# A change to a kernel

A Trainium2 kernel in Tile for eight cores. Each change is traced through the code before it is run; then its result is given, and at the end why.

## The inputs

From the reference program:

~~~python
kernel_name = 'mk_flamingo_gated_d2_seqx_r8_11a623'
~~~

The reference program's inputs, by name, type and shape, before any split over the cores:

~~~text
x: bfloat16 [16, 128, 128]
ctx_1024: bfloat16 [16, 128, 128]
g_xattn: bfloat16 [2]
g_ffn: bfloat16 [2]
L0_xattn_Wq: bfloat16 [128, 128]
L0_xattn_bq: bfloat16 [128]
L0_xattn_Wk: bfloat16 [128, 128]
L0_xattn_bk: bfloat16 [128]
L0_xattn_Wv: bfloat16 [128, 128]
L0_xattn_bv: bfloat16 [128]
L0_xattn_Wo: bfloat16 [128, 128]
L0_xattn_bo: bfloat16 [128]
L0_ffn_router_w: bfloat16 [128, 8]
L0_ffn_router_b: bfloat16 [8]
L0_ffn_w1: bfloat16 [8, 128, 1024]
L0_ffn_w2: bfloat16 [8, 512, 128]
L1_xattn_w_q: bfloat16 [128, 128]
L1_xattn_w_k: bfloat16 [128, 128]
L1_xattn_w_v: bfloat16 [128, 128]
L1_xattn_w_o: bfloat16 [128, 128]
L1_ffn_W1: bfloat16 [8, 128, 512]
L1_ffn_b1: bfloat16 [8, 512]
L1_ffn_W2: bfloat16 [8, 512, 128]
L1_ffn_b2: bfloat16 [8, 128]
~~~

## The kernel

This version passes the check below. Parts that the changes do not touch are left out, as marked.

~~~python
from concourse import mybir
from concourse.ap import AP
from concourse.bass import MemoryType
F32 = mybir.dt.float32
BF16 = mybir.dt.bfloat16
I32 = mybir.dt.int32
ACTF = mybir.ActivationFunctionType
ALU = mybir.AluOpType
AX = mybir.AxisListType
class _P:
    def __init__(self, dt):
        self.dt, self.bank = dt, None
    def __getitem__(self, k):
        return _L(self, (("g", k),))
class _L:
    def __init__(self, p, ch):
        self.p, self.ch = p, ch
    def __getitem__(self, k):
        return _L(self.p, self.ch + (("g", k),))
    def __getattr__(self, n):
        if n.startswith("__"):
            raise AttributeError(n)
        return lambda *a, **kw: _L(self.p, self.ch + (("m", n, a, kw),))
    def on(self, banks):
        a = banks[self.p.bank][self.p.dt]
        for c in self.ch:
            a = a[c[1]] if c[0] == "g" else getattr(a, c[1])(*c[2], **c[3])
        return a
def kw_pow(a):
    return ALU.pow in [x for x in a if isinstance(x, ALU)]
_ALT = [49, 56, 65, 76, 78, 79, 83, 88, 91, 97, 99, 102, 121, 138, 151, 155, 157, 182, 197, 199, 202, 280, 297, 384, 394, 398, 493, 589, 590, 594, 616, 637, 666, 668, 676, 682]
_ORDER = [
    3, 33, 0, 32, 48, 34, 4, 43, 5, 35, 45, 44, 6, 47, 36, 46, 40, 2, 38, 41, 7, 42, 1, 8,
    37, 9, 50, 39, 10, 51, 54, 63, 55, 60, 107, 11, 52, 58, 56, 64, 61, 53, 67, 59, 12, 62, 57, 68,
    70, 13, 65, 71, 69, 168, 76, 175, 66, 14, 72, 77, 80, 73, 49, 81, 15, 74, 75, 78, 104, 83, 16, 90,
    86, 121, 79, 82, 108, 17, 91, 84, 85, 87, 136, 18, 88, 96, 122, 103, 89, 97, 105, 19, 106, 92, 123, 125,
    100, 20, 101, 93, 94, 102, 21, 95, 109, 138, 22, 119, 99, 120, 23, 128, 129, 130, 110, 131, 24, 124, 132, 137,
    133, 98, 134, 135, 25, 139, 111, 169, 112, 176, 113, 177, 114, 170, 379, 383, 143, 178, 115, 171, 179, 116, 380, 117,
    144, 118, 140, 381, 182, 384, 382, 126, 385, 141, 145, 127, 172, 142, 386, 187, 389, 173, 387, 388, 399, 174, 390, 391,
    146, 188, 395, 392, 400, 164, 396, 401, 393, 183, 189, 394, 184, 402, 397, 403, 185, 437, 438, 404, 186, 398, 405, 406,
    407, 408, 409, 410, 411, 412, 413, 414, 193, 415, 416, 190, 417, 418, 419, 194, 420, 191, 421, 422, 423, 192, 424, 203,
    425, 426, 427, 195, 428, 199, 429, 430, 431, 432, 204, 433, 439, 440, 205, 441, 434, 442, 443, 444, 445, 446, 447, 448,
    435, 449, 450, 451, 452, 453, 454, 455, 436, 456, 457, 458, 459, 460, 147, 461, 462, 463, 26, 464, 148, 465, 466, 467,
    149, 468, 27, 472, 469, 473, 28, 477, 470, 29, 478, 196, 30, 471, 200, 31, 198, 474, 202, 197, 475, 201, 479, 181,
    476, 480, 180, 150, 154, 152, 481, 156, 241, 155, 482, 483, 484, 151, 485, 242, 153, 243, 157, 244, 245, 486, 487, 488,
    489, 165, 158, 490, 166, 246, 247, 159, 248, 249, 250, 491, 495, 167, 251, 252, 492, 253, 163, 496, 254, 255, 493, 256,
    161, 257, 258, 160, 497, 494, 510, 259, 162, 260, 498, 261, 262, 263, 264, 265, 503, 499, 511, 505, 501, 266, 267, 506,
    512, 502, 268, 269, 270, 271, 272, 206, 504, 207, 208, 209, 500, 210, 211, 212, 213, 513, 214, 215, 273, 216, 217, 218,
    507, 219, 220, 221, 222, 223, 224, 508, 225, 226, 227, 228, 229, 509, 230, 231, 232, 233, 234, 235, 236, 514, 237, 274,
    238, 515, 516, 275, 239, 519, 537, 538, 541, 542, 545, 546, 549, 517, 518, 521, 522, 525, 526, 529, 530, 240, 535, 536,
    539, 540, 543, 544, 547, 533, 548, 520, 523, 524, 527, 528, 531, 532, 550, 276, 534, 277, 278, 552, 279, 281, 551, 280,
    282, 283, 284, 286, 287, 288, 285, 289, 553, 554, 555, 556, 557, 558, 559, 560, 561, 562, 563, 564, 565, 566, 567, 568,
    290, 291, 569, 292, 293, 570, 294, 571, 295, 299, 572, 296, 300, 573, 297, 301, 298, 314, 574, 302, 662, 309, 666, 303,
    315, 307, 310, 305, 304, 316, 308, 306, 317, 311, 663, 312, 667, 664, 313, 665, 318, 319, 668, 671, 320, 669, 672, 323,
    324, 670, 327, 328, 331, 332, 335, 336, 321, 322, 325, 725, 326, 329, 330, 333, 338, 334, 674, 341, 342, 345, 346, 349,
    350, 353, 354, 339, 340, 343, 678, 344, 347, 348, 351, 337, 352, 673, 675, 682, 679, 355, 677, 357, 358, 359, 360, 361,
    362, 363, 364, 676, 726, 356, 683, 365, 366, 367, 727, 368, 704, 684, 680, 685, 681, 686, 369, 370, 371, 372, 687, 688,
    689, 373, 690, 691, 692, 374, 693, 694, 695, 696, 697, 375, 698, 699, 700, 376, 701, 702, 705, 706, 707, 703, 377, 708,
    709, 710, 378, 711, 712, 713, 714, 715, 716, 575, 717, 718, 719, 579, 720, 721, 576, 722, 723, 728, 577, 580, 724, 578,
    729, 730, 731, 581, 584, 736, 582, 585, 737, 583, 738, 587, 586, 739, 591, 595, 588, 732, 596, 617, 649, 589, 590, 592,
    733, 593, 597, 598, 599, 600, 734, 594, 601, 602, 603, 604, 605, 735, 606, 607, 608, 609, 610, 611, 740, 612, 613, 614,
    615, 618, 619, 620, 616, 621, 622, 623, 624, 625, 626, 627, 628, 629, 741, 630, 631, 632, 633, 634, 635, 742, 636, 638,
    637, 639, 640, 641, 743, 643, 744, 642, 644, 645, 646, 650, 651, 652, 647, 648, 653, 654, 655, 656, 657, 658, 659, 745,
    746, 660, 661,
]
class _Rec:
    def __init__(self, nc, tc, banks, warm):
        self.nc, self.tc, self.banks, self.warm, self.ops = nc, tc, banks, warm, []
        self.shadow = banks[0]
        self.sec = "l0"
    def eng(self, name):
        rec = self
        class E:
            def __getattr__(s, m):
                return lambda *a, **kw: rec.add(name, m, a, kw)
        return E()
    def ap(self, x):
        return x.on({None: self.shadow}) if isinstance(x, _L) else x
    def key(self, x):
        if isinstance(x, _L):
            return x.p, 1
        if not isinstance(x, AP) or x.space != MemoryType.SB:
            return None, 0
        st = x.ap[0][0]
        idx = [x.offset % st]
        for s, n in x.ap[1:]:
            if s == 1 and n > 8:
                idx = [i + k for i in idx for k in list(range(0, n, 4)) + [n - 1]]
            elif s:
                idx = [i + s * k for i in idx for k in range(n)]
        m = 0
        u = 1 if st <= 64 else 4
        for i in set(i // u for i in idx):
            m |= 1 << i
        return x.name, m
    def add(self, e, m, a, kw):
        names = ["out", "in0", "in1", "in2", "in3", "in4"]
        allv = dict(zip(names, a))
        allv.update(kw)
        wr = [allv[k] for k in ("out", "accum_out") if allv.get(k) is not None]
        rd = [v for k, v in allv.items() if k not in ("out", "accum_out") and isinstance(v, (AP, _L))]
        if m == "matmul" and not kw.get("start", True):
            rd = rd + wr
        o = self.ap(wr[0])
# ... lines 105 to 111 left out
        alt = None
        if m in ("copy", "tensor_copy") and e in ("scalar", "vector"):
            alt = ("scalar", "copy", a, kw) if e == "vector" else ("vector", "tensor_copy", a, kw)
        elif m == "activation" and a[2] == ACTF.Relu and len(kw) == 0:
            alt = ("vector", "tensor_scalar", (a[0], a[1], 0.0, None, ALU.max), {})
        elif e == "vector" and not psum:
            ar = (ALU.mult, ALU.add, ALU.subtract)
            if m == "tensor_tensor" and a[3] in ar:
# ... lines 120 to 126 left out
    def push(self, e, fn, rd, wr, d, m):
        self.ops.append(dict(e=e, fn=fn, rd=[self.key(x) for x in rd], wr=[self.key(x) for x in wr], d=d, m=m, sec=self.sec, x=0.1))
    def res(self, v):
        return v.on(self.banks) if isinstance(v, _L) else v
    def cost(self, e, m, a, kw, o, n, rd):
        if m == "dma_start":
            return 0.37 if e == "sync" else 0.53
        sb = all(not isinstance(x, _L) for x in rd) and o.space == MemoryType.SB
        bf = sb and o.dtype == BF16 and all(self.ap(x).dtype == BF16 for x in rd[:1])
        ptr = sum(1 for x in rd[1:] if m == "tensor_scalar") * 0.06 + (0.06 if m == "scalar_tensor_tensor" and len(rd) > 2 else 0)
# ... lines 137 to 180 left out
    def deps(self):
        last = {}
        for i, o in enumerate(self.ops):
# ... lines 184 to 197 left out
            for k, m in o["rd"]:
                if k is not None:
                    last[k][1].append((i, m))
            for k, m in o["wr"]:
                if k is not None:
                    w, r = last[k]
                    last[k] = ([x for x in w if x[1] & ~m or x[0] == i] + [(i, m)], [x for x in r if x[1] & ~m or x[0] == i])
            dp.discard(i)
            o["dp"] = dp
    LEVEL = {"dma": 100.0}
    LAT = {"tensor": 0.2, "vector": 0.17, "scalar": 0.2, "gpsimd": 0.2, "sync": 0.0}
    def lat(self, j, i):
        a, b = self.ops[j], self.ops[i]
        if a["m"] == "dma_start":
            return 0.0
        if a["e"] == b["e"]:
            return 0.0 if a["e"] == "tensor" else 0.13 if a["m"] != "bcast" else 3.0
        return self.LAT[a["e"]]
    def schedule(self):
        ops = self.ops
        for i in _ALT:
            ops[i]["e"], ops[i]["d"], ops[i]["fn"] = ops[i]["alt"]
        self.deps()
        n = len(ops)
        succ = [[] for _ in ops]
        for i, o in enumerate(ops):
            for j in o["dp"]:
                succ[j].append(i)
        pr = [0.0] * n
        for i in range(n - 1, -1, -1):
# ... lines 228 to 232 left out
        for i in range(n):
            if not left[i]:
                cand.setdefault(ops[i]["e"], set()).add(i)
        free = {"tensor": 0.3, "vector": 0.3, "scalar": 1.6, "gpsimd": 1.2, "sync": 0.3}
# ... lines 237 to 245 left out
        def need(i):
            for k, m in ops[i]["wr"]:
                if isinstance(k, _P) and k.bank is None:
                    return k
            return None
        while len(order) < n:
# ... lines 252 to 254 left out
            s = max(free[ops[i]["e"]], ready[i])
            if need(i) is not None:
                s = max(s, fbt)
            o = ops[i]
            e = o["e"]
            k = need(i)
            if k is not None:
                b = min(fb, key=lambda b: bank_free[b])
                k.bank = b
# ... lines 264 to 270 left out
            if o["m"] == "matmul":
                sticky = {t for t in succ[i] if ops[t]["m"] == "matmul" and ops[t]["wr"] == o["wr"]}
            order.append(i)
            cand[e].discard(i)
            for p in set(k for k, m in o["rd"] + o["wr"] if isinstance(k, _P)):
                users[p] -= 1
                bank_free[p.bank] = max(bank_free[p.bank], f + 0.2)
                if not users[p]:
                    bank_own[p.bank] = None
            for t in succ[i]:
                ready[t] = max(ready[t], f + self.lat(i, t))
                left[t] -= 1
                if not left[t]:
                    cand.setdefault(ops[t]["e"], set()).add(t)
        self.order = order
        return max(o["f"] for o in ops)
    def emit(self):
        pe = 0.4
        with self.tc.manual_schedule():
            for i in self.order:
                o = self.ops[i]
                if o["e"] == "tensor":
                    self.warm(int((o["s"] - pe) * (1150 if pe < 5.2 else 1750)))
                    pe = o["f"]
                o["fn"]()
def input_shard_spec():
    sh = (("core_a", "core_b", "hbm"), None, None)
    return {"x": sh, "ctx_1024": sh}
def kernel(tc, ins, outs):
    nc = tc.nc
    out = outs[0]
    ins = {k: v[:] for k, v in ins.items()}
    with tc.sbuf_pool(name="cst", bufs=1) as cst, tc.psum_pool(name="ps", bufs=1) as psp:
        banks = []
        for i in range(8):
            t = psp.tile([128, 512], F32, name=f"bank{i}")
            banks.append({F32: t[:], BF16: t[:].bitcast(BF16)})
        ones_b = cst.tile([128, 128], BF16, name="ones_b")
        def warm(cols):
            while cols >= 20:
                n = min(128, cols)
                nc.tensor.matmul(banks[7][F32][:, 0:n], lhsT=ones_b[:, 0:128], rhs=ones_b[:, 0:n], start=True, stop=True)
                cols -= n
        rec = _Rec(nc, tc, banks[:7], warm)
        V, S, G, T, Q = (rec.eng(n) for n in ("vector", "scalar", "gpsimd", "tensor", "sync"))
        def C(shape, dt, name):
            return cst.tile(shape, dt, name=name)
        def ps(tag, dt=F32):
            return _P(dt)
# ... lines 320 to 322 left out
        WQ, WK, WV, WO, LQ, LK, LV, LO = range(8)
# ... lines 324 to 335 left out
        def D(out, in_, x=0.06):
            Q.dma_start(out=out, in_=in_)
            rec.ops[-1]["x"] = x
# ... lines 339 to 349 left out
        D(out=rw_b[:], in_=ins["L0_ffn_router_w"])
        D(out=rb_b[:], in_=ins["L0_ffn_router_b"].partition_broadcast(128))
        D(out=gates_b[:, 2:4], in_=ins["g_ffn"].partition_broadcast(128))
        for c in range(2):
            cs = slice(256 * c, 256 * c + 256)
            gs = slice(512 + 256 * c, 768 + 256 * c)
            D(out=w1[:, :, cs], in_=ins["L0_ffn_w1"][:, :, cs].rearrange("e k f -> k e f"), x=1.59)
            D(out=w1[:, :, gs], in_=ins["L0_ffn_w1"][:, :, gs].rearrange("e k f -> k e f"), x=1.59)
        for c in range(2):
            cs = slice(256 * c, 256 * c + 256)
            D(out=w2[:, c], in_=ins["L0_ffn_w2"][:, cs, :].rearrange("e (k c) d -> k e c d", c=2), x=1.59)
        for i in (LK, LQ, LV, LO):
            D(out=wnat[:, i, :], in_=ins[names[i]], x=0.18)
        for k in range(2):
            D(out=b1n[4 * k : 4 * k + 4, :], in_=ins["L1_ffn_b1"].rearrange("(e k) f -> k e f", k=2)[k])
            D(out=b2r[4 * k : 4 * k + 4, :], in_=ins["L1_ffn_b2"].rearrange("(e k) f -> k e f", k=2)[k])
        for c in range(2):
            cs = slice(256 * c, 256 * c + 256)
            D(out=W1[:, :, cs], in_=ins["L1_ffn_W1"][:, :, cs].rearrange("e k f -> k e f"), x=1.59)
        for c in range(2):
            cs = slice(256 * c, 256 * c + 256)
            D(out=W2[:, c], in_=ins["L1_ffn_W2"][:, cs, :].rearrange("e (k c) d -> k e c d", c=2), x=1.59)
        idp = C([128, 136], BF16, "idp")
        V.memset(idp[:], 0.0)
        half = C([128, 1], F32, "half")
        V.memset(half[:], -0.5)
        id_f = C([128, 128], F32, "id_f")
        V.memset(id_f[:], 0.0)
        m2z = [C([128, 128], BF16, f"m2z{j}") for j in range(2)]
        nmx = [C([128, 4, 32], BF16, f"nmx{j}") for j in range(2)]
        G.affine_select(out=idp[:, 0:128], in_=idp[:, 0:128], compare_op=ALU.not_equal, fill=1.0, base=0, pattern=[[-1, 128]], channel_multiplier=1)
        ioi = C([128, 8], I32, "ioi")
        G.iota(ioi[:], pattern=[[-1, 8]], base=8, channel_multiplier=1)
        rec.sec = "dma"
        G.dma_start(out=bcol[:, 2:3], in_=ins["L0_xattn_bv"].rearrange("(p o) -> p o", o=1))
        G.dma_start(out=bo_r[:], in_=ins["L0_xattn_bo"].rearrange("(o p) -> o p", o=1))
        G.dma_start(out=gates_b[:, 0:2], in_=ins["g_xattn"].partition_broadcast(128))
        rec.sec = "l0"
        G.affine_select(out=idp[:, 128:136], in_=idp[:, 128:136], compare_op=ALU.not_equal, fill=1.0, base=0, pattern=[[-1, 8]], channel_multiplier=1)
        id_b = idp[:, 0:128]
        win = AP(id_b.tensor, id_b.offset, [id_b.ap[0], (1, 128), (1, 8)])
        sel = C([128, 8], F32, "sel")
        V.tensor_scalar(ioi[:], ioi[:], 7, None, ALU.bitwise_and)
        V.tensor_scalar(sel[:], ioi[:], 0.0, 1.0 / 2048.0, ALU.is_equal, ALU.mult)
        id8 = C([128, 128, 8], BF16, "id8")
        V.memset(id8[:], 0.0)
        for t in (nmx[0], nmx[1], m2z[0], m2z[1]):
            V.memset(t[:], 0.0)
        ones_f = C([128, 128], F32, "ones_f")
        V.memset(ones_f[:], 1.0 / 128.0)
        st0 = {}
        def stats_a(src, name):
            st = C([128, 6], F32, name + "st")
            mv = C([128, 2], F32, name + "mv")
            rs = C([128, 1], F32, name + "rs")
            V.bn_stats(st[:], src)
            V.bn_aggr(mv[:], st[:])
            V.tensor_scalar(rs[:], mv[:, 1:2], 1e-5, None, ALU.add)
            return mv, rs
        def stats(src, name):
            mv, rs = stats_a(src, name)
            G.tensor_tensor(rs[:], rs[:], half[:], ALU.pow)
            return mv, rs
        xf = C([128, 2, 128], F32, "xf")
        S.copy(xf[:], x_b[:])
        st0[0] = stats(x_b[:, 0, :], "s00")
        p = ps("a1")
        for b in range(2):
            T.matmul(p[:, b : b + 1], lhsT=ctx_b[:, b, :], rhs=ones_b[:, 0:1], start=True, stop=True)
        csum = C([128, 2, 2], BF16, "csum")
        V.tensor_copy(csum[:, 0, :], p[:, 0:2])
        V.tensor_tensor(csum[:, 1, :], p[:, 0:2], csum[:, 0, :], ALU.subtract)
        wkT = C([128, 128], BF16, "wkT")
        p = ps("a0", BF16)
        T.transpose(p[:, 0:128], wnat[:, WK, :], id_b)
        S.copy(wkT[:], p[:, 0:128])
        ctxT = C([128, 2, 128], BF16, "ctxT")
        p = ps("b0", BF16)
        for b in range(2):
            T.transpose(p[:, b * 128 : b * 128 + 128], ctx_b[:, b, :], id_b)
        S.copy(ctxT[:], p[:, 0:256])
        st0[1] = stats(x_b[:, 1, :], "s01")
        wqm = C([128, 1], F32, "wqm")
# ... lines 433 to 448 left out
        A = C([128, 2, 8], F32, "A")
# ... lines 450 to 464 left out
        bo_p = ps("b0")
        T.matmul(pmv[0], lhsT=sB[:, 0, :], rhs=A[:, 0, :], start=False, stop=True, skip_group_check=True)
        V.tensor_copy(sB[:, 1, :], pq[:, 0:1].broadcast_to([128, 128]))
        rec.sec = "l0_0"
# ... lines 469 to 477 left out
        p = ps("b1", BF16)
        T.transpose(p[:, 0:128], wnat[:, WO, :], id_b)
        S.copy(woT[:], p[:, 0:128])
        rec.sec = "l0_1"
        T.matmul(pmv[1], lhsT=sB[:, 1, :], rhs=A[:, 1, :], start=False, stop=True, skip_group_check=True)
        rec.sec = "l0_0"
        S.activation(ew[0][:], pmv[0], ACTF.Exp, bias=nm[0][:], accum_out=es[0][:])
# ... lines 485 to 490 left out
        T.matmul(p[:, 0:128], lhsT=wnat[:, WV, :], rhs=woT[:], start=True, stop=True)
        S.copy(Mm[:], p[:, 0:128])
        for h in (slice(0, 4), slice(4, 8)):
            V.tensor_tensor(D2[0][:, :, h], win[:, :, h], ew[0][:, h].unsqueeze(1).broadcast_to([128, 128, 4]), ALU.mult)
        Vp = C([128, 2, 128], BF16, "Vp")
        p = ps("b1")
        for b in range(2):
            T.matmul(p[:, 128 * b : 128 * b + 128], lhsT=ctxT[:, b, :], rhs=Mm[:], start=True, stop=True)
        S.copy(Vp[:], p[:, 0:256])
        tg = C([128, 4], F32, "tg")
        S.activation(tg[:], gates_b[:], ACTF.Tanh)
        bvB = C([128, 128], BF16, "bvB")
        G.tensor_copy(bvB[:], bcol[:, 2:3].broadcast_to([128, 128]))
        T.matmul(bo_p[:, 0:128], lhsT=bvB[:], rhs=woT[:], start=True, stop=False)
        T.matmul(bo_p[:, 0:128], lhsT=ones_b[0:1, 0:128], rhs=bo_r[:], start=False, stop=True)
        G.affine_select(out=id_f[:], in_=id_f[:], compare_op=ALU.not_equal, fill=1.0, base=0, pattern=[[-1, 128]], channel_multiplier=1)
        G.affine_select(out=id8[:], in_=id8[:], compare_op=ALU.not_equal, fill=1.0, base=0, pattern=[[-1, 128], [0, 8]], channel_multiplier=1)
# ... lines 508 to 515 left out
        rec.sec = "l0_1"
        for h in (slice(0, 4), slice(4, 8)):
            V.tensor_tensor(D2[1][:, :, h], win[:, :, h], ew[1][:, h].unsqueeze(1).broadcast_to([128, 128, 4]), ALU.mult)
        rec.sec = "l0_0"
        rw_f = C([128, 8], F32, "rw_f")
        V.tensor_copy(rw_f[:], rw_b[:])
        p = ps("b1")
        T.matmul(p[:, 0:8], lhsT=ones_f[:], rhs=rw_f[:], start=True, stop=True)
        rwc = C([128, 8], F32, "rwc")
        V.tensor_tensor(rwc[:], rw_f[:], p[:, 0:8], ALU.subtract)
        V.tensor_tensor(er[0][:], er[0][:], tg[:, 0:1], ALU.mult)
        bo_t = C([128, 128], F32, "bo_t")
        S.activation(bo_t[:], bo_p[:, 0:128], ACTF.Identity, scale=tg[:, 0:1])
        V.tensor_tensor(xc[:, 0, :], bo_t[:], xf[:, 0, :], ALU.add)
        V.scalar_tensor_tensor(x1[0][:], pa[0][:, 0:128], er[0][:, 0:1], xc[:, 0, :], ALU.mult, ALU.add)
        rec.sec = "l0_1"
        for d in range(8):
            T.matmul(pa[1][:, 0:128], lhsT=D2[1][:, :, d], rhs=Vp[:, 1, :], start=(d == 0), stop=(d == 7))
        rb_f = C([128, 8], F32, "rb_f")
        V.tensor_copy(rb_f[:], rb_b[:])
        V.tensor_tensor(er[1][:], er[1][:], tg[:, 0:1], ALU.mult)
        V.tensor_tensor(xc[:, 1, :], bo_t[:], xf[:, 1, :], ALU.add)
        V.scalar_tensor_tensor(x1[1][:], pa[1][:, 0:128], er[1][:, 0:1], xc[:, 1, :], ALU.mult, ALU.add)
        def expand(z, mask, j, name):
            zm = C([128, 8, 128], BF16, f"{name}zm{j}")
            Dm = C([128, 128, 8], BF16, f"{name}D{j}")
            for h in range(2):
                sl = slice(4 * h, 4 * h + 4)
                V.tensor_tensor(Dm[:, :, sl], id8[:, :, sl], mask[:, sl].unsqueeze(1).broadcast_to([128, 128, 4]), ALU.mult)
                p = ps("x")
                T.matmul(p[:], lhsT=z[:], rhs=Dm[:, :, sl].rearrange("p t e -> p e t"), start=True, stop=True)
                for k in range(2):
                    o = zm[:, 4 * h + 2 * k : 4 * h + 2 * k + 2, :]
                    i = p[:, 256 * k : 256 * k + 256].rearrange("p (e t) -> p e t", e=2)
                    if k:
                        V.tensor_copy(o, i)
                    else:
                        S.copy(o, i)
            return zm, Dm
        def norm_bf(x, mv, rs, name):
            z = C([128, 128], BF16, name)
            nb = C([128, 1], F32, name + "b")
            V.tensor_scalar(nb[:], mv[:, 0:1], rs[:, 0:1], -1.0, ALU.mult, ALU.mult)
            S.activation(z[:], x[:], ACTF.Identity, bias=nb[:], scale=rs[:])
            return z
        def route(j):
            rec.sec = f"rt_{j}"
            x = x1[j]
            mv, rs = stats(x[:], f"s1{j}")
            p = ps(f"a{j}")
            T.transpose(p[:, 0:128], x[:], id_f[:])
            xTf = C([128, 128], F32, f"xTf{j}")
            S.copy(xTf[:], p[:, 0:128])
            p = ps(f"a{j}")
            T.matmul(p[:, 0:8], lhsT=xTf[:], rhs=rwc[:], start=True, stop=True)
            lg = C([128, 8], F32, f"lg{j}")
            V.scalar_tensor_tensor(lg[:], p[:, 0:8], rs[:, 0:1], rb_f[:], ALU.mult, ALU.add)
            nmx = C([128, 1], F32, f"nmx1{j}")
            V.tensor_reduce(nmx[:], lg[:], AX.X, ALU.max, negate=True)
            oh = C([128, 8], BF16, f"oh{j}")
            V.tensor_scalar(oh[:], lg[:], nmx[:, 0:1], 0.0, ALU.add, ALU.is_ge)
            z = norm_bf(x, mv, rs, f"n1{j}")
            zm, Dm = expand(z, oh[:], j, "f0")
            el = C([128, 8], F32, f"el{j}")
            sm = C([128, 1], F32, f"sm1{j}")
            S.activation(el[:], lg[:], ACTF.Exp, bias=nmx[:], accum_out=sm[:])
            V.reciprocal(sm[:], sm[:])
            V.tensor_scalar(sm[:], sm[:], tg[:, 2:3], 0.5, ALU.mult, ALU.mult)
            if str(j) in "":
                ohs = C([128, 8], F32, f"ohs{j}")
                V.tensor_scalar(ohs[:], oh[:], sm[:, 0:1], None, ALU.mult)
                sm = ohs
            return zm, Dm, sm
        def ffn0(j, zm, Dm, sm):
            u = C([128, 2, 2, 128], BF16, f"u0{j}")
            for c in range(2):
# ... lines 592 to 612 left out
            else:
                ys = C([128, 2, 512], BF16, f"ys0{j}")
                for h in range(2):
                    py = ps(f"b{j}")
                    for c in range(2):
                        for q in range(2):
                            T.matmul(py[:], lhsT=u[:, c, q, :], rhs=w2[:, c, 4 * h : 4 * h + 4, q, :], start=(c + q == 0), stop=(c + q == 2))
                    S.copy(ys[:, h, :], py[:])
                pm = ps(f"a{j}")
                for e in range(8):
                    T.matmul(pm[:, 0:128], lhsT=Dm[:, :, e], rhs=ys[:, e // 4, 128 * (e % 4) : 128 * (e % 4) + 128], start=(e == 0), stop=(e == 7))
                x = C([128, 128], F32, f"x2_{j}")
                V.scalar_tensor_tensor(x[:], pm[:, 0:128], sm[:, 0:1], x1[j][:], ALU.mult, ALU.add)
            return x
        lT = {}
        def attn_weights():
# ... lines 629 to 638 left out
            V.tensor_scalar(e4f[:], e4i[:], 0.0, None, ALU.is_equal)
            E4 = C([128, 4, 128], BF16, "E4")
            G.tensor_copy(E4[:], e4f[:].unsqueeze(2).broadcast_to([128, 4, 128]))
            lqm = C([128, 1], F32, "lqm")
            lqc = C([128, 128], BF16, "lqc")
# ... lines 644 to 646 left out
            for i, dt in ((LK, BF16), (LV, BF16), (LQ, BF16), (LO, F32)):
                t = C([128, 128], dt, f"lT{i}")
                p = ps("a1", BF16)
                T.transpose(p[:, 0:128], lqc[:] if i == LQ else wnat[:, i, :], id_b)
                S.copy(t[:], p[:, 0:128])
                lT[i] = t
            kT = C([128, 2, 128], BF16, "kT")
            p = ps("a1")
            T.matmul(p[:, 0:256], lhsT=lT[LK][:], rhs=ctxT[:], start=True, stop=True)
            S.copy(kT[:], p[:, 0:256])
            kT4 = C([128, 2, 4, 128], BF16, "kT4")
            for i in range(4):
# ... lines 659 to 662 left out
            for b in range(2):
                T.matmul(p[:, 128 * b : 128 * b + 128], lhsT=ctxT[:, b, :], rhs=lT[LV][:], start=True, stop=True)
            S.copy(va[:, :, :, 0:8], p[:, 0:256].rearrange("p (b h d) -> p b h d", b=2, d=8))
            return kT4, va, E4
        def attn(j, x, kT4, va, E4):
            rec.sec = f"aa_{j}"
            mv, rs = stats(x[:], f"s2{j}")
            p = ps(f"a{j}")
            T.transpose(p[:, 0:128], x[:], id_f[:])
            xT = C([128, 128], BF16, f"xT2{j}")
            S.copy(xT[:], p[:, 0:128])
            p = ps(f"a{j}")
            T.matmul(p[:, 0:128], lhsT=lT[LQ][:], rhs=xT[:], start=True, stop=True)
            qu = C([128, 128], BF16, f"qu{j}")
            S.copy(qu[:], p[:, 0:128])
            nmf = C([128, 4, 4], F32, f"nmf{j}")
            sc = C([128, 2, 4, 128], BF16, f"sc{j}")
            for g in range(4):
                r = slice(32 * g, 32 * g + 32)
                pS = ps("s")
                T.matmul(pS[:], lhsT=qu[r, :], rhs=kT4[r, j].rearrange("p i k -> p (i k)"), start=True, stop=True)
                if g >= 2:
                    S.copy(sc[:, g - 2].rearrange("p i k -> p (i k)"), pS[:])
                else:
                    V.tensor_reduce(nmf[:, g, :], pS[:].rearrange("p (i k) -> p i k", i=4), AX.X, ALU.max, negate=True)
            f1 = C([128, 2, 4, 64], BF16, f"scf1{j}")
            f2 = C([128, 2, 4, 32], BF16, f"scf2{j}")
            V.tensor_tensor(f1[:], sc[:, :, :, 0:64], sc[:, :, :, 64:128], ALU.max)
            V.tensor_tensor(f2[:], f1[:, :, :, 0:32], f1[:, :, :, 32:64], ALU.max)
            V.tensor_reduce(nmf[:, 2:4, :], f2[:], AX.X, ALU.max, negate=True)
            p = ps(f"a{j}")
            T.matmul(p[:, 0:128], lhsT=xT[:], rhs=lT[LQ][:], start=True, stop=True)
            qs = C([128, 128], BF16, f"qs{j}")
            V.tensor_scalar(qs[:], p[:, 0:128], rs[:, 0:1], None, ALU.mult)
            p = ps(f"a{j}", BF16)
            T.transpose(p[:, 0:128], qs[:], id_b)
            qT = C([128, 128], BF16, f"qT{j}")
            S.copy(qT[:], p[:, 0:128])
            V.tensor_scalar(nmx[j][:, :, 0:4], nmf[:], rs[:, 0:1], None, ALU.mult)
            p = ps("t", BF16)
            T.transpose(p[:, 0:128], nmx[j][:].rearrange("p g i -> p (g i)"), id_b)
            mT = C([128, 128], BF16, f"mT{j}")
            S.copy(mT[:], p[:, 0:128])
            rec.sec = f"ab_{j}"
            PT = C([128, 4, 4, 128], BF16, f"PT{j}")
            for h in range(2):
                pTs = [ps("s"), ps("s")]
                for i in range(4):
                    for g in (2 * h, 2 * h + 1):
                        r = slice(32 * g, 32 * g + 32)
                        o = pTs[g % 2][:, 128 * i : 128 * i + 128]
                        T.matmul(o, lhsT=E4[r, i, :], rhs=mT[r, :], start=True, stop=False)
                        T.matmul(o, lhsT=kT4[r, j, i, :], rhs=qT[r, :], start=False, stop=True)
                for g in (2 * h, 2 * h + 1):
                    S.activation(PT[:, g].rearrange("p i t -> p (i t)"), pTs[g % 2][:], ACTF.Exp)
            po = ps("o")
            for h in range(16):
                T.matmul(po[:, 16 * h : 16 * h + 9], lhsT=PT[:, h // 4, h % 4, :], rhs=va[:, j, h, :], start=True, stop=True)
            pov = po[:, 0:256].rearrange("p (h c) -> p h c", c=16)
            rec_ = C([128, 16], F32, f"rec{j}")
            V.reciprocal(rec_[:], pov[:, :, 8])
            on = C([128, 16, 8], F32, f"on{j}")
            V.tensor_tensor(on[:], pov[:, :, 0:8], rec_[:].unsqueeze(2).broadcast_to([128, 16, 8]), ALU.mult)
            p = ps("t")
            T.transpose(p[:, 0:128], on[:].rearrange("p h c -> p (h c)"), id_f[:])
            oT = C([128, 128], F32, f"oT{j}")
            S.copy(oT[:], p[:, 0:128])
            p = ps(f"a{j}")
            T.matmul(p[:, 0:128], lhsT=oT[:], rhs=lT[LO][:], start=True, stop=True)
            x3 = C([128, 128], F32, f"x3_{j}")
            V.scalar_tensor_tensor(x3[:], p[:, 0:128], tg[:, 1:2], x[:], ALU.mult, ALU.add)
            return x3
        b1p = {}
        cc1 = {}
        def ffn1_setup():
            rec.sec = "set_f"
            tri = C([128, 8, 10], I32, "tri")
            for k in range(2):
                G.iota(tri[:, 4 * k : 4 * k + 4, :], pattern=[[2, 4], [8, 5], [2, 2]], base=k - 17, channel_multiplier=0)
            thr = C([128, 8, 10], F32, "thr")
            tmk = C([128, 8, 10], F32, "tmk")
# ... lines 744 to 762 left out
        def ffn1(j, x):
            sgn, thr, tgh = cc1["sgn"], cc1["thr"], cc1["tgh"]
            rec.sec = f"fr_{j}"
            mv, rs = stats(x[:], f"s3{j}")
            a2 = C([128, 1], F32, f"a2{j}")
            V.tensor_tensor(a2[:], x[:, 0:1], x[:, 1:2], ALU.add)
            V.scalar_tensor_tensor(a2[:], mv[:, 0:1], -2.0, a2[:], ALU.mult, ALU.add)
            V.tensor_tensor(a2[:], a2[:], rs[:], ALU.mult)
            sw = C([128, 8, 10], F32, f"sw{j}")
            V.scalar_tensor_tensor(sw[:].rearrange("p e n -> p (e n)"), thr[:].rearrange("p e n -> p (e n)"), a2[:, 0:1], sgn[:], ALU.is_le, ALU.mult)
            m2p = m2z[j]
            m2 = m2p[:, 0:8]
            V.tensor_reduce(m2, sw[:], AX.X, ALU.add)
            z = norm_bf(x, mv, rs, f"n3{j}")
            p = ps(f"b{j}", BF16)
            T.transpose(p[:, 0:128], m2p[:], id_b)
            zm, Dm = expand(z, m2, j, "f1")
            mTt = C([128, 128], BF16, f"mTt{j}")
            S.copy(mTt[:], p[:, 0:128])
            rec.sec = f"fg_{j}"
            us = []
            for k in range(2):
                ph = ps(f"b{j}")
                for q in range(4):
                    col = 256 * (q // 2) + q % 2
                    o = ph[:, q * 128 : q * 128 + 128]
                    T.matmul(o, lhsT=b1p[k][:, col : col + 255 : 2], rhs=mTt[:], start=True, stop=False)
                    for e in range(4):
                        T.matmul(o, lhsT=W1[:, 2 * e + k, col : col + 255 : 2], rhs=zm[:, 4 * k + e, :], start=False, stop=(e == 3))
                u = C([128, 4, 128], BF16, f"u1{j}{k}")
                S.activation(u[:].rearrange("p q t -> p (q t)"), ph[:], ACTF.Relu)
                us.append(u)
            if str(j) in "1":
                mine = C([128, 128], BF16, f"mine{j}")
# ... lines 797 to 809 left out
            else:
                ys = C([128, 2, 512], BF16, f"ys1{j}")
                for k in range(2):
# ... lines 813 to 815 left out
                    if k:
                        V.tensor_copy(ys[:, k, 256:512], py[:, 256:512])
                        S.copy(ys[:, k, 0:256], py[:, 0:256])
                    else:
                        S.copy(ys[:, k, :], py[:])
                rec.sec = f"ft_{j}"
                pm = ps(f"a{j}")
                T.matmul(pm[:, 0:128], lhsT=mTt[:], rhs=b2r[:], start=True, stop=False)
                for k in range(2):
                    for e in range(4):
                        T.matmul(pm[:, 0:128], lhsT=Dm[:, :, 4 * k + e], rhs=ys[:, k, 128 * e : 128 * e + 128], start=False, stop=(k == 1 and e == 3))
                mine = C([128, 128], BF16, f"mine{j}")
                V.scalar_tensor_tensor(mine[:], pm[:, 0:128], tgh[:, 0:1], x[:], ALU.mult, ALU.add)
# ... lines 829 to 833 left out
        def bcast(j, mine):
            def go():
                if "c" not in st:
                    st["c"] = tc.collective(replica_groups=[list(range(8))], shared_outs=[every[0][:], every[1][:]], sems=2)
                    st["cc"] = st["c"].__enter__()
                st["cc"].remote_dma_broadcast_einops(every[j][:], mine[:], remote_sem=st["cc"].sems[j], repeat="R (q t) f -> S q R (t f)", sizes={"t": 2})
            rec.push("gpsimd", go, [mine[:]], [every[j][:]], 0.1, "bcast")
        def wait(j):
            def go():
                st["cc"].wait_inc(st["cc"].sems[j], 16, acquire=[every[j][:]])
                st["n"] = st.get("n", 0) + 1
                if st["n"] == 2:
                    st["c"].__exit__(None, None, None)
            rec.push("gpsimd", go, [every[j][:]], [every[j][:]], 0.1, "wait")
        def store(j):
            rec.push("sync", lambda: nc.sync.dma_start(out=outv[j], in_=every[j][:]), [every[j][:]], [], 0.4, "dma_start")
            rec.ops[-1]["x"] = 0.76
# ... lines 851 to 853 left out
        for j in range(2):
            x2 = ffn0(j, *route(j))
            x3.append(attn(j, x2, *aw))
        ms = []
        for j in range(2):
# ... lines 859 to 866 left out
~~~

## The check

Each version is built for the chip and then run in the instruction-level simulator with its race detector on. The run must end, and the outputs must be finite and agree with the reference within bounds. A version can fail by a data race, a semaphore race, a deadlock, NaN or inf, wrong values, a read of memory that it has not written, or a refusal by the build. The simulator fills memory that was never written with NaN and refuses most reads of bytes that still belong to an earlier tile. Tile gives a tile its slot at its first write; tiles of one tag take their slots in the order in which the code first writes them, while other ready work may be reordered; a deadlock over slots is found when the kernel is built.

## Change 1, to the kernel above

~~~diff
--- before.py
+++ after.py
@@ -28,40 +28,40 @@
         return a
 def kw_pow(a):
     return ALU.pow in [x for x in a if isinstance(x, ALU)]
-_ALT = [49, 56, 65, 76, 78, 79, 83, 88, 91, 97, 99, 102, 121, 138, 151, 155, 157, 182, 197, 199, 202, 280, 297, 384, 394, 398, 493, 589, 590, 594, 616, 637, 666, 668, 676, 682]
+_ALT = [58, 64, 78, 80, 81, 85, 99, 101, 104, 123, 126, 128, 138, 140, 150, 153, 155, 184, 187, 197, 201, 283, 300, 326, 390, 401, 526, 589, 591, 653, 675, 692, 694]
 _ORDER = [
-    3, 33, 0, 32, 48, 34, 4, 43, 5, 35, 45, 44, 6, 47, 36, 46, 40, 2, 38, 41, 7, 42, 1, 8,
-    37, 9, 50, 39, 10, 51, 54, 63, 55, 60, 107, 11, 52, 58, 56, 64, 61, 53, 67, 59, 12, 62, 57, 68,
-    70, 13, 65, 71, 69, 168, 76, 175, 66, 14, 72, 77, 80, 73, 49, 81, 15, 74, 75, 78, 104, 83, 16, 90,
-    86, 121, 79, 82, 108, 17, 91, 84, 85, 87, 136, 18, 88, 96, 122, 103, 89, 97, 105, 19, 106, 92, 123, 125,
-    100, 20, 101, 93, 94, 102, 21, 95, 109, 138, 22, 119, 99, 120, 23, 128, 129, 130, 110, 131, 24, 124, 132, 137,
-    133, 98, 134, 135, 25, 139, 111, 169, 112, 176, 113, 177, 114, 170, 379, 383, 143, 178, 115, 171, 179, 116, 380, 117,
-    144, 118, 140, 381, 182, 384, 382, 126, 385, 141, 145, 127, 172, 142, 386, 187, 389, 173, 387, 388, 399, 174, 390, 391,
-    146, 188, 395, 392, 400, 164, 396, 401, 393, 183, 189, 394, 184, 402, 397, 403, 185, 437, 438, 404, 186, 398, 405, 406,
-    407, 408, 409, 410, 411, 412, 413, 414, 193, 415, 416, 190, 417, 418, 419, 194, 420, 191, 421, 422, 423, 192, 424, 203,
-    425, 426, 427, 195, 428, 199, 429, 430, 431, 432, 204, 433, 439, 440, 205, 441, 434, 442, 443, 444, 445, 446, 447, 448,
-    435, 449, 450, 451, 452, 453, 454, 455, 436, 456, 457, 458, 459, 460, 147, 461, 462, 463, 26, 464, 148, 465, 466, 467,
-    149, 468, 27, 472, 469, 473, 28, 477, 470, 29, 478, 196, 30, 471, 200, 31, 198, 474, 202, 197, 475, 201, 479, 181,
-    476, 480, 180, 150, 154, 152, 481, 156, 241, 155, 482, 483, 484, 151, 485, 242, 153, 243, 157, 244, 245, 486, 487, 488,
-    489, 165, 158, 490, 166, 246, 247, 159, 248, 249, 250, 491, 495, 167, 251, 252, 492, 253, 163, 496, 254, 255, 493, 256,
-    161, 257, 258, 160, 497, 494, 510, 259, 162, 260, 498, 261, 262, 263, 264, 265, 503, 499, 511, 505, 501, 266, 267, 506,
-    512, 502, 268, 269, 270, 271, 272, 206, 504, 207, 208, 209, 500, 210, 211, 212, 213, 513, 214, 215, 273, 216, 217, 218,
-    507, 219, 220, 221, 222, 223, 224, 508, 225, 226, 227, 228, 229, 509, 230, 231, 232, 233, 234, 235, 236, 514, 237, 274,
-    238, 515, 516, 275, 239, 519, 537, 538, 541, 542, 545, 546, 549, 517, 518, 521, 522, 525, 526, 529, 530, 240, 535, 536,
-    539, 540, 543, 544, 547, 533, 548, 520, 523, 524, 527, 528, 531, 532, 550, 276, 534, 277, 278, 552, 279, 281, 551, 280,
-    282, 283, 284, 286, 287, 288, 285, 289, 553, 554, 555, 556, 557, 558, 559, 560, 561, 562, 563, 564, 565, 566, 567, 568,
-    290, 291, 569, 292, 293, 570, 294, 571, 295, 299, 572, 296, 300, 573, 297, 301, 298, 314, 574, 302, 662, 309, 666, 303,
-    315, 307, 310, 305, 304, 316, 308, 306, 317, 311, 663, 312, 667, 664, 313, 665, 318, 319, 668, 671, 320, 669, 672, 323,
-    324, 670, 327, 328, 331, 332, 335, 336, 321, 322, 325, 725, 326, 329, 330, 333, 338, 334, 674, 341, 342, 345, 346, 349,
-    350, 353, 354, 339, 340, 343, 678, 344, 347, 348, 351, 337, 352, 673, 675, 682, 679, 355, 677, 357, 358, 359, 360, 361,
-    362, 363, 364, 676, 726, 356, 683, 365, 366, 367, 727, 368, 704, 684, 680, 685, 681, 686, 369, 370, 371, 372, 687, 688,
-    689, 373, 690, 691, 692, 374, 693, 694, 695, 696, 697, 375, 698, 699, 700, 376, 701, 702, 705, 706, 707, 703, 377, 708,
-    709, 710, 378, 711, 712, 713, 714, 715, 716, 575, 717, 718, 719, 579, 720, 721, 576, 722, 723, 728, 577, 580, 724, 578,
-    729, 730, 731, 581, 584, 736, 582, 585, 737, 583, 738, 587, 586, 739, 591, 595, 588, 732, 596, 617, 649, 589, 590, 592,
-    733, 593, 597, 598, 599, 600, 734, 594, 601, 602, 603, 604, 605, 735, 606, 607, 608, 609, 610, 611, 740, 612, 613, 614,
-    615, 618, 619, 620, 616, 621, 622, 623, 624, 625, 626, 627, 628, 629, 741, 630, 631, 632, 633, 634, 635, 742, 636, 638,
-    637, 639, 640, 641, 743, 643, 744, 642, 644, 645, 646, 650, 651, 652, 647, 648, 653, 654, 655, 656, 657, 658, 659, 745,
-    746, 660, 661,
+    3, 32, 33, 0, 34, 50, 4, 43, 5, 37, 47, 45, 6, 44, 46, 1, 38, 7, 48, 49, 2, 8, 39, 9,
+    51, 52, 36, 35, 10, 53, 56, 41, 57, 40, 54, 109, 11, 42, 65, 60, 58, 62, 55, 69, 63, 12, 61, 59,
+    66, 70, 106, 13, 72, 67, 73, 71, 78, 171, 68, 14, 74, 79, 82, 75, 64, 83, 15, 76, 77, 80, 177, 85,
+    16, 170, 92, 179, 88, 123, 81, 110, 84, 17, 93, 181, 86, 180, 87, 89, 138, 18, 90, 98, 107, 108, 105, 91,
+    124, 99, 19, 127, 94, 125, 102, 20, 103, 95, 96, 104, 21, 97, 111, 140, 22, 121, 101, 122, 23, 130, 131, 132,
+    112, 133, 24, 134, 139, 135, 100, 136, 137, 25, 141, 128, 113, 114, 115, 116, 385, 389, 126, 172, 117, 118, 386, 178,
+    119, 145, 120, 173, 387, 390, 388, 129, 391, 146, 185, 189, 174, 147, 392, 184, 395, 190, 175, 393, 186, 396, 142, 394,
+    191, 187, 406, 397, 188, 402, 398, 400, 176, 407, 143, 403, 399, 408, 166, 195, 401, 192, 148, 144, 409, 405, 404, 410,
+    444, 445, 411, 196, 412, 193, 413, 414, 194, 415, 206, 416, 417, 418, 202, 419, 197, 420, 421, 422, 423, 207, 424, 425,
+    426, 208, 427, 428, 429, 430, 431, 432, 433, 434, 435, 436, 437, 438, 439, 440, 446, 447, 448, 441, 449, 450, 451, 452,
+    453, 454, 455, 442, 456, 457, 458, 459, 460, 461, 462, 443, 463, 464, 465, 466, 467, 149, 468, 469, 470, 471, 472, 26,
+    150, 473, 474, 475, 200, 27, 151, 203, 476, 198, 28, 484, 204, 477, 485, 29, 199, 479, 478, 201, 30, 480, 205, 31,
+    481, 182, 482, 183, 486, 483, 487, 152, 156, 154, 488, 158, 153, 209, 489, 490, 155, 491, 492, 160, 157, 210, 159, 493,
+    494, 161, 495, 496, 167, 168, 211, 497, 212, 213, 169, 214, 215, 163, 216, 217, 502, 498, 218, 165, 219, 220, 503, 221,
+    499, 222, 162, 223, 224, 500, 225, 164, 504, 517, 226, 501, 227, 505, 228, 229, 230, 231, 232, 508, 510, 512, 509, 506,
+    233, 234, 513, 235, 236, 237, 238, 239, 507, 240, 244, 511, 245, 246, 247, 248, 249, 250, 251, 241, 518, 252, 253, 254,
+    255, 521, 256, 257, 514, 519, 258, 522, 259, 520, 260, 261, 515, 262, 523, 263, 264, 265, 266, 516, 529, 530, 533, 527,
+    528, 531, 532, 535, 536, 539, 540, 534, 537, 538, 524, 541, 542, 267, 543, 268, 242, 269, 525, 270, 271, 272, 526, 273,
+    544, 274, 275, 243, 563, 564, 565, 566, 545, 546, 549, 550, 553, 276, 554, 557, 558, 547, 548, 551, 279, 561, 277, 280,
+    284, 278, 285, 552, 555, 556, 559, 560, 281, 562, 282, 286, 283, 287, 567, 568, 569, 570, 571, 572, 573, 288, 574, 575,
+    576, 577, 578, 289, 290, 579, 291, 292, 580, 293, 294, 295, 296, 581, 297, 582, 298, 302, 583, 299, 303, 300, 584, 304,
+    301, 317, 305, 673, 677, 312, 674, 308, 318, 306, 675, 313, 310, 309, 676, 319, 311, 307, 320, 314, 321, 315, 322, 682,
+    316, 323, 683, 678, 324, 327, 328, 331, 332, 335, 679, 336, 339, 340, 329, 330, 325, 680, 333, 334, 337, 343, 338, 341,
+    342, 326, 681, 344, 345, 346, 349, 350, 685, 353, 354, 357, 358, 363, 364, 365, 366, 347, 348, 351, 690, 352, 361, 355,
+    356, 359, 360, 684, 367, 368, 369, 370, 737, 686, 694, 688, 362, 371, 372, 373, 374, 691, 689, 687, 716, 375, 376, 377,
+    378, 695, 738, 696, 379, 697, 698, 699, 380, 700, 701, 702, 692, 703, 704, 381, 693, 705, 706, 717, 382, 718, 707, 739,
+    708, 709, 710, 383, 711, 712, 713, 384, 714, 719, 720, 721, 715, 722, 723, 585, 724, 589, 725, 726, 727, 728, 586, 729,
+    730, 731, 587, 732, 590, 733, 734, 588, 735, 740, 736, 741, 742, 591, 594, 743, 592, 595, 748, 593, 749, 597, 596, 750,
+    602, 606, 600, 598, 744, 628, 607, 603, 601, 599, 751, 604, 605, 608, 609, 610, 611, 745, 612, 613, 614, 615, 616, 617,
+    746, 618, 619, 620, 621, 622, 623, 747, 624, 625, 626, 629, 630, 752, 631, 627, 632, 633, 634, 635, 636, 753, 637, 638,
+    639, 640, 641, 642, 754, 643, 644, 645, 646, 647, 755, 649, 648, 650, 756, 651, 652, 654, 653, 655, 656, 657, 660, 661,
+    662, 658, 659, 663, 664, 665, 666, 667, 668, 669, 757, 670, 758, 671, 672,
 ]
 class _Rec:
     def __init__(self, nc, tc, banks, warm):
@@ -376,7 +376,7 @@
         id_f = C([128, 128], F32, "id_f")
         V.memset(id_f[:], 0.0)
         m2z = [C([128, 128], BF16, f"m2z{j}") for j in range(2)]
-        nmx = [C([128, 4, 32], BF16, f"nmx{j}") for j in range(2)]
+        nmx = [[C([128, 4, 32], BF16, f"nmx{j}{h}") for h in range(2)] for j in range(2)]
         G.affine_select(out=idp[:, 0:128], in_=idp[:, 0:128], compare_op=ALU.not_equal, fill=1.0, base=0, pattern=[[-1, 128]], channel_multiplier=1)
         ioi = C([128, 8], I32, "ioi")
         G.iota(ioi[:], pattern=[[-1, 8]], base=8, channel_multiplier=1)
@@ -393,7 +393,7 @@
         V.tensor_scalar(sel[:], ioi[:], 0.0, 1.0 / 2048.0, ALU.is_equal, ALU.mult)
         id8 = C([128, 128, 8], BF16, "id8")
         V.memset(id8[:], 0.0)
-        for t in (nmx[0], nmx[1], m2z[0], m2z[1]):
+        for t in (*nmx[0], *nmx[1], m2z[0], m2z[1]):
             V.memset(t[:], 0.0)
         ones_f = C([128, 128], F32, "ones_f")
         V.memset(ones_f[:], 1.0 / 128.0)
@@ -542,9 +542,13 @@
             for h in range(2):
                 sl = slice(4 * h, 4 * h + 4)
                 V.tensor_tensor(Dm[:, :, sl], id8[:, :, sl], mask[:, sl].unsqueeze(1).broadcast_to([128, 128, 4]), ALU.mult)
-                p = ps("x")
-                T.matmul(p[:], lhsT=z[:], rhs=Dm[:, :, sl].rearrange("p t e -> p e t"), start=True, stop=True)
+                if h:
+                    p = ps("x")
+                    T.matmul(p[:], lhsT=z[:], rhs=Dm[:, :, sl].rearrange("p t e -> p e t"), start=True, stop=True)
                 for k in range(2):
+                    if not h:
+                        p = ps("x")
+                        T.matmul(p[:, 256 * k : 256 * k + 256], lhsT=z[:], rhs=Dm[:, :, 2 * k : 2 * k + 2].rearrange("p t e -> p e t"), start=True, stop=True)
                     o = zm[:, 4 * h + 2 * k : 4 * h + 2 * k + 2, :]
                     i = p[:, 256 * k : 256 * k + 256].rearrange("p (e t) -> p e t", e=2)
                     if k:
@@ -698,11 +702,14 @@
             T.transpose(p[:, 0:128], qs[:], id_b)
             qT = C([128, 128], BF16, f"qT{j}")
             S.copy(qT[:], p[:, 0:128])
-            V.tensor_scalar(nmx[j][:, :, 0:4], nmf[:], rs[:, 0:1], None, ALU.mult)
-            p = ps("t", BF16)
-            T.transpose(p[:, 0:128], nmx[j][:].rearrange("p g i -> p (g i)"), id_b)
-            mT = C([128, 128], BF16, f"mT{j}")
-            S.copy(mT[:], p[:, 0:128])
+            mT = []
+            for h in range(2):
+                V.tensor_scalar(nmx[j][h][:, 2 * h : 2 * h + 2, 0:4], nmf[:, 2 * h : 2 * h + 2, :], rs[:, 0:1], None, ALU.mult)
+                p = ps("t", BF16)
+                T.transpose(p[:, 0:128], nmx[j][h][:].rearrange("p g i -> p (g i)"), id_b)
+                m = C([128, 128], BF16, f"mT{j}{h}")
+                S.copy(m[:], p[:, 0:128])
+                mT.append(m)
             rec.sec = f"ab_{j}"
             PT = C([128, 4, 4, 128], BF16, f"PT{j}")
             for h in range(2):
@@ -711,7 +718,7 @@
                     for g in (2 * h, 2 * h + 1):
                         r = slice(32 * g, 32 * g + 32)
                         o = pTs[g % 2][:, 128 * i : 128 * i + 128]
-                        T.matmul(o, lhsT=E4[r, i, :], rhs=mT[r, :], start=True, stop=False)
+                        T.matmul(o, lhsT=E4[r, i, :], rhs=mT[h][r, :], start=True, stop=False)
                         T.matmul(o, lhsT=kT4[r, j, i, :], rhs=qT[r, :], start=False, stop=True)
                 for g in (2 * h, 2 * h + 1):
                     S.activation(PT[:, g].rearrange("p i t -> p (i t)"), pTs[g % 2][:], ACTF.Exp)
~~~

### Trace

1. The diff, hunk by hunk.
 - `_ALT` and `_ORDER` are replaced; the highest operation index goes from 746 to 758.
 - `nmx` becomes a 2 by 2 list of [128, 4, 32] BF16 tiles named `f"nmx{j}{h}"`, in pool `cst` with `bufs=1`.
 - The memset loop covers four `nmx` tiles instead of two.
 - In `expand`, the h = 0 half gets two 256-column matmuls into two PSUM placeholders; h = 1 keeps one 512-column matmul.
 - In `attn`, the scaling, transpose and copy that build `mT` are split by h; the tiles are named `f"mT{j}{h}"`.
 - The score matmul reads `mT[h][r, :]`.

2. Operation count. The memsets add 2. `expand` gains one matmul per call and is called in `route` and `ffn1` for j = 0, 1, so 4. `attn` gains one tensor_scalar, one transpose and one copy per j, so 6. 2 + 4 + 6 = 12, and 746 + 12 = 758. The new order has the right length. How `schedule` consumes it lies partly in lines left out, as does the creation of each `alt`, so single `_ALT` indices cannot be checked.

3. `expand`, h = 0. `V.tensor_tensor(Dm[:, :, sl], ...)` writes e = 0..3. At k = 0, a new `p` takes a matmul into columns 0:256 with rhs `Dm[:, :, 0:2]` as (e, t), 2 × 128 = 256 columns; the S.copy reads 0:256 into `zm[:, 0:2, :]`. At k = 1, another `p` takes columns 256:512 from `Dm[:, :, 2:4]`, and V.tensor_copy reads 256:512 into `zm[:, 2:4, :]`. Each read equals its write.
 Could `start=True` on one half clear the other? The Trainium skill's PSUM page says a first matmul clears the bits of its bank and quadrants, not data; here each is a single start-and-stop matmul with no open accumulation beside it in its `_P`. No damage arises.

4. `expand`, h = 1. `if h:` assigns `p` before the k loop and the 512-column matmul fills the bank, one 2 KiB bank in fp32. Both k copies read this `p`; `if not h` is skipped, so the stale `p` from h = 0 is never read.

5. `attn`, values. For h = 0, the tensor_scalar writes groups 0:2, columns 0:4 of `nmx[j][0]` from `nmf[:, 0:2, :]`, which the g = 0, 1 reductions wrote. For h = 1 it writes groups 2:4 from `nmf[:, 2:4, :]`, written by the reduction of `f2`. The rest of each tile is zero from the memset, so the transpose reads nothing unwritten. After the transpose, row 32g + i holds group g. The score loop reads `mT[h][r, :]` with r = 32g and g in {2h, 2h+1}, exactly the groups filled in that half. Last trip: h = 1, g = 3, rows 96:128 of `mT[1]`. Values are right if the tiles hold their own bytes.

6. Do the new names belong to these tiles alone? `mT00`, `mT01`, `mT10`, `mT11`: the existing `mTt{j}` differs. `nmx` now expands to `nmx00`, `nmx01`, `nmx10`, `nmx11`. In `route` an existing line reads `nmx = C([128, 1], F32, f"nmx1{j}")`, which expands to `nmx10` for j = 0 and `nmx11` for j = 1. Before the change the long-lived pair was `nmx0` and `nmx1`, which met neither. Now `nmx[1][0]` and the row maximum of `route(0)` are both `nmx10`, and `nmx[1][1]` and the row maximum of `route(1)` are both `nmx11`.

7. What does an equal name do? `C` is `cst.tile(shape, dt, name=name)` with no tag. A tile without a tag takes its name as its tag, and tiles of one tag share `bufs` slots; `cst` has `bufs=1`. One slot, sized to the larger tile (256 bytes per partition), must then serve both tiles. The separate shapes and dtypes do not part them.

8. Running `nmx11` by hand. First write: `V.memset(t[:], 0.0)` on `nmx[1][1]` in the setup, which takes the only slot. Second tile's first write: `V.tensor_reduce(nmx[:], lg[:], AX.X, ALU.max, negate=True)` in `route(1)`. It needs the slot released, and release depends on all accessors of the first tile. The last of these is `T.transpose(p[:, 0:128], nmx[j][h][:].rearrange(...), id_b)` at j = 1, h = 1 in `attn(1, ...)`.
 Does that transpose come after the reduce by data? It reads scaled `nmf`, scaled by `rs` of `stats(x[:])` with x the `x2` of `ffn0(1, *route(1))`. That x2 rests on `Dm` and `sm`, which rest on `oh` and the Exp, both reading `nmx` from the reduce. So the reduce waits for the transpose and the transpose waits for the reduce. The cycle is closed whatever order is chosen.

9. `nmx10` likewise: `route(0)` writes it while `nmx[1][0]` is held until `attn(1)`. The data path to `attn(1)` does not itself need `route(0)`, but `tc.manual_schedule()` emits a fixed order, and there the layer-0 routing of j = 0 precedes the attention of j = 1. This is a second block, dependent on the order rather than on data.

10. Could the recorder's dependency tracking dissolve the clash? `key` returns `x.name` with a mask of the elements covered; if the two tiles share that name it only adds ordering edges among recorded operations. It frees no slot and gives no second address. Nothing printed does.

11. Weighing. The arithmetic of both splits, the PSUM halves and the zero padding close. The clash of `nmx10` and `nmx11` in a one-slot pool does not; for `nmx11` the wait is circular on every schedule. A slot cycle is found when the kernel is built, before any value is computed. A stale read of replaced bytes would be the lesser alternative if the slot were handed over early. The forecast is a deadlock over the slot.

Verdict before the run: it deadlocks (chance of passing: 7 in 100).

### Result

The version deadlocked.

~~~text
concourse.bass_interp.DeadlockException: Deadlock detected!
Tile nmx11_244 (needed by I-546, InstTensorReduce from kernel.py::109) is waiting for a slot of tag 'nmx11' (without tag= or offset=, a tile's tag is its name) of pool 'cst' (bufs=1); all of that tag's slots are held by nmx11_131.
If the tiles on a line above must be live at the same time, raise bufs= for their tag or give some of them another tag.
Core 0, ins I-547, InstBNStatsAggregate from kernel.py::109 deadlocked waiting for instruction I-546, InstTensorReduce from kernel.py::109 to start in instruction I-547
Core 0, ins I-550, InstTensorScalarPtr from kernel.py::109 deadlocked waiting for instruction I-546, InstTensorReduce from kernel.py::109 to complete in instruction I-550
Core 0, ins I-560, InstTensorScalarPtr from kernel.py::125 deadlocked waiting for instruction I-547, InstBNStatsAggregate from kernel.py::109 to complete in instruction I-560
Core 0, ins I-563, InstTensorTensor from kernel.py::109 deadlocked waiting for instruction I-560, InstTensorScalarPtr from kernel.py::125 to complete in instruction I-563
Core 0, ins I-572, InstMatmult from concourse/kernel
~~~

## Trying a fix

Step 8 already found this fault. The tag 'nmx11' of pool 'cst' (bufs=1) is held by nmx11_131, the zeroed tile `nmx[1][1]`, and wanted by nmx11_244, the row maximum that I-546, the InstTensorReduce, writes in `route(1)`. Step 9's `nmx10` is the same slip; renaming the four new tiles mends both.

~~~diff
--- before.py
+++ after.py
@@ -377,5 +377,5 @@
         V.memset(id_f[:], 0.0)
         m2z = [C([128, 128], BF16, f"m2z{j}") for j in range(2)]
-        nmx = [[C([128, 4, 32], BF16, f"nmx{j}{h}") for h in range(2)] for j in range(2)]
+        nmx = [[C([128, 4, 32], BF16, f"nmxz{j}{h}") for h in range(2)] for j in range(2)]
         G.affine_select(out=idp[:, 0:128], in_=idp[:, 0:128], compare_op=ALU.not_equal, fill=1.0, base=0, pattern=[[-1, 128]], channel_multiplier=1)
         ioi = C([128, 8], I32, "ioi")
~~~

The tags `nmxz00` to `nmxz11` meet no printed name, so each padded tile and each row maximum has its own slot and neither waits for the other. The cost is two small extra slots in `cst`, at most 256 bytes per partition each. The number and order of recorded operations stay the same, so `_ORDER` still fits. A left-out line or a second fault in the new order, hidden by the deadlock, is the remaining risk. Chance of passing: 88 in 100.

The patched version passed the check.

The run confirms that the rename lets the build finish and the outputs agree with the reference; the patched version was not run on a chip. The patch cures the fault by giving the padded tiles tags of their own. It keeps every split of the change and gives up only a little space in `cst`. Renaming the row maximum `f"nmx1{j}"` in `route` would part the same names. The `nmx10` pair was not tested alone.

## Why change 1 failed

The deciding rule is printed in the message: without tag= or offset=, a tile's tag is its name, and pool `cst` has one slot per tag. The different shapes and dtypes of two tiles do not part them. Before the change the padded tiles were `nmx0` and `nmx1`, and the missing second index kept them apart from the row maxima `f"nmx1{j}"`.

On a chip. The build stops while the instructions are being ordered, so no program exists and nothing reaches a chip.

The trace in hindsight. The forecast was right. One claim is too wide: step 8's "whatever order is chosen", repeated in step 11 as "on every schedule". The cycle needs the memset of `nmx[1][1]` to take the slot before the reduce, as it did here. Nothing printed shows that an order with that memset after the one-hot and the Exp of `route(1)` would also block, since the row maximum would then have had its last reader. Step 6 decided it by expanding the names, and step 8 closed the cycle. The result settles step 7's rule and rules out the stale-read alternative of step 11. Step 9's second block, on `nmx10`, rests on the order, whose use lies partly in left-out lines; the message lists only `nmx11`, so no run shows it alone. The patched version has neither collision. Step 8's link from `ffn0` to `x2` rests partly on left-out lines; the printed else branch supports it. The recount in step 2 holds: 2 + 4 + 6 = 12, and 746 + 12 = 758.

To carry over. When a change adds an index to tile names in a `bufs=1` pool where an untagged tile's name is its tag, expand every formatted name for all index values and compare them with the names already in use, including locals of other functions. A shared name does no harm where the first tile's last use can finish before the second tile's first write.
